# Attention phase: storage for the reciprocal softmax denominators in the ring's output entries

A Trainium2 kernel in raw Bass, reviewed for correctness before it was run.

## The reference

~~~python
import numpy as np
import jax
import jax.numpy as jnp
def _softmax(x, axis=-1):
    return jax.nn.softmax(x, axis=axis)
def _gelu(x):
    return jax.nn.gelu(x, approximate=True)
def _silu(x):
    return jax.nn.silu(x)
def _sigmoid(x):
    return jax.nn.sigmoid(x)
def _layernorm(x, axis=-1, eps=1e-05):
    m = jnp.mean(x, axis=axis, keepdims=True)
    v = jnp.var(x, axis=axis, keepdims=True)
    return (x - m) / jnp.sqrt(v + eps)
def _scatter_add(tgt, idx, src, axis=0):
    return tgt.at[idx].add(src)
def _segment_sum(src, seg, n):
    return jax.ops.segment_sum(src, seg, n)
kernel_name = 'mk_macaron_d1_jaxref_r8_1388b2'
def setup_inputs(seed: int=0):
    np.random.seed(seed)
    _w = jnp.asarray
    def _L0_attn_setup():
        import jax, jax.numpy as jnp
        import numpy as np
        N_EMBED = 128
        N_HEADS = 16
        HEAD_SIZE = N_EMBED // N_HEADS
        key = jax.random.key(seed)
        ks = jax.random.split(key, 9)
        d = N_EMBED
        s = 1.0 / np.sqrt(d)
        return {'x': jax.random.normal(ks[0], (2, 256, d), dtype=jnp.float32), 'Wq': jax.random.uniform(ks[1], (d, d), jnp.float32, -s, s), 'bq': jax.random.uniform(ks[2], (d,), jnp.float32, -s, s), 'Wk': jax.random.uniform(ks[3], (d, d), jnp.float32, -s, s), 'bk': jax.random.uniform(ks[4], (d,), jnp.float32, -s, s), 'Wv': jax.random.uniform(ks[5], (d, d), jnp.float32, -s, s), 'bv': jax.random.uniform(ks[6], (d,), jnp.float32, -s, s), 'Wo': jax.random.uniform(ks[7], (d, d), jnp.float32, -s, s), 'bo': jax.random.uniform(ks[8], (d,), jnp.float32, -s, s)}
    _L0_attn_in = _L0_attn_setup()
    def _L0_ffn_setup():
        import jax, jax.numpy as jnp
        import numpy as np
        B, S, D, F, E = (8, 128, 128, 512, 8)
        EPS = 1e-05
        key = jax.random.key(seed)
        ks = jax.random.split(key, 4)
        s = 0.02
        return {'input_features': jax.random.normal(ks[0], (B, S, D), jnp.float32), 'centroids': jax.random.normal(ks[1], (E, D), jnp.float32) * 0.1, 'ln_g': jnp.ones((E, D), jnp.float32), 'ln_b': jnp.zeros((E, D), jnp.float32), 'w1': jax.random.normal(ks[2], (E, D, F), jnp.float32) * s, 'b1': jnp.zeros((E, F), jnp.float32), 'w2': jax.random.normal(ks[3], (E, F, D), jnp.float32) * s, 'b2': jnp.zeros((E, D), jnp.float32)}
    _L0_ffn_in = _L0_ffn_setup()
    _d = {'L0_attn_x': _L0_attn_in['x'], 'L0_attn_Wq': _L0_attn_in['Wq'], 'L0_attn_bq': _L0_attn_in['bq'], 'L0_attn_Wk': _L0_attn_in['Wk'], 'L0_attn_bk': _L0_attn_in['bk'], 'L0_attn_Wv': _L0_attn_in['Wv'], 'L0_attn_bv': _L0_attn_in['bv'], 'L0_attn_Wo': _L0_attn_in['Wo'], 'L0_attn_bo': _L0_attn_in['bo'], 'L0_ffn_centroids': _L0_ffn_in['centroids'], 'L0_ffn_ln_g': _L0_ffn_in['ln_g'], 'L0_ffn_ln_b': _L0_ffn_in['ln_b'], 'L0_ffn_w1': _L0_ffn_in['w1'], 'L0_ffn_b1': _L0_ffn_in['b1'], 'L0_ffn_w2': _L0_ffn_in['w2'], 'L0_ffn_b2': _L0_ffn_in['b2']}
    _x0 = _d['L0_attn_x']
    _d['L0_attn_x'] = jax.random.normal(jax.random.fold_in(jax.random.key(seed), 1), (4, 1024, 128), dtype=_x0.dtype)
    del _x0
    return _d
def reference(L0_attn_x, L0_attn_Wq, L0_attn_bq, L0_attn_Wk, L0_attn_bk, L0_attn_Wv, L0_attn_bv, L0_attn_Wo, L0_attn_bo, L0_ffn_centroids, L0_ffn_ln_g, L0_ffn_ln_b, L0_ffn_w1, L0_ffn_b1, L0_ffn_w2, L0_ffn_b2):
    def _L0_attn_ref(x, Wq, bq, Wk, bk, Wv, bv, Wo, bo):
        import jax, jax.numpy as jnp
        import numpy as np
        N_EMBED = 128
        N_HEADS = 16
        HEAD_SIZE = N_EMBED // N_HEADS
        B, T, D = x.shape
        H, Hd = (N_HEADS, HEAD_SIZE)
        q = (x @ Wq + bq).reshape(B, T, H, Hd).transpose(0, 2, 1, 3)
        k = (x @ Wk + bk).reshape(B, T, H, Hd).transpose(0, 2, 1, 3)
        v = (x @ Wv + bv).reshape(B, T, H, Hd).transpose(0, 2, 1, 3)
        scores = jnp.einsum('bhqd,bhkd->bhqk', q, k) * Hd ** (-0.5)
        causal = jnp.tril(jnp.ones((T, T), dtype=bool))
        scores = jnp.where(causal[None, None], scores, -jnp.inf)
        probs = jax.nn.softmax(scores, axis=-1)
        out = jnp.einsum('bhqk,bhkd->bhqd', probs, v)
        out = out.transpose(0, 2, 1, 3).reshape(B, T, D)
        return out @ Wo + bo
    def _L0_ffn_ref(input_features, centroids, ln_g, ln_b, w1, b1, w2, b2):
        import jax, jax.numpy as jnp
        import numpy as np
        B, S, D, F, E = (8, 128, 128, 512, 8)
        EPS = 1e-05
        x = input_features.reshape(-1, D)
        aff = jax.lax.stop_gradient(x @ centroids.T)
        eid = jnp.argmax(aff, axis=-1)
        alpha = jax.nn.sigmoid(jnp.sum(x * centroids[eid], axis=-1, keepdims=True))
        mu = jnp.mean(x, axis=-1, keepdims=True)
        var = jnp.mean((x - mu) ** 2, axis=-1, keepdims=True)
        xn = (x - mu) * jax.lax.rsqrt(var + EPS)
        xln = xn * ln_g[eid] + ln_b[eid]
        onehot = jax.nn.one_hot(eid, E, dtype=x.dtype)
        ffn = jnp.zeros_like(x)
        for e in range(E):
            h = jax.nn.relu(xln @ w1[e] + b1[e])
            ffn = ffn + onehot[:, e:e + 1] * (h @ w2[e] + b2[e])
        out = x + alpha * ffn
        return out.reshape(input_features.shape)
    x = L0_attn_x
    x = x + 0.5 * _L0_ffn_ref(_layernorm(x, axis=-1), L0_ffn_centroids, L0_ffn_ln_g, L0_ffn_ln_b, L0_ffn_w1, L0_ffn_b1, L0_ffn_w2, L0_ffn_b2)
    x = x + _L0_attn_ref(_layernorm(x, axis=-1), L0_attn_Wq, L0_attn_bq, L0_attn_Wk, L0_attn_bk, L0_attn_Wv, L0_attn_bv, L0_attn_Wo, L0_attn_bo)
    x = x + 0.5 * _L0_ffn_ref(_layernorm(x, axis=-1), L0_ffn_centroids, L0_ffn_ln_g, L0_ffn_ln_b, L0_ffn_w1, L0_ffn_b1, L0_ffn_w2, L0_ffn_b2)
    return x
_drawn_inputs = setup_inputs
def setup_inputs(seed=0):
    import zlib
    import numpy as np
    out = dict(_drawn_inputs(seed))
    spreads = {'L0_ffn_ln_g': (1.0, 0.6),
     'L0_ffn_ln_b': (0.0, 0.8),
     'L0_ffn_b1': (0.0, 0.545),
     'L0_ffn_b2': (0.0, 0.1)}
    factors = {'L0_attn_Wq': 6.24,
     'L0_attn_bq': 8.0,
     'L0_attn_Wk': 6.267,
     'L0_attn_bk': 64.0,
     'L0_attn_Wv': 2.82,
     'L0_attn_bv': 2.72}
    for name, (base, spread) in spreads.items():
        noise = np.random.default_rng([zlib.crc32(name.encode()), seed]).standard_normal(out[name].shape)
        drawn = base * np.exp(spread * noise) if base else spread * noise
        out[name] = jnp.asarray(drawn.astype(out[name].dtype))
    for name, factor in factors.items():
        out[name] = (out[name] * factor).astype(out[name].dtype)
    return out
~~~

## The kernel before

This version failed with a data race:

~~~text
RaceCondition: Single-core race (core 0)
WRITE(a_rden) without proper synchronization with prior op READ(a_rden) which is DVE instruction #1331, but this WRITE is only synchronized with DVE instructions through #1330.
Prior Instruction I-5276 : DVE TensorTensor wait:S[a_rden_ready]>=33 out=[dt.float32@att_sb_set+4192:[[5120, 128], [128, 4], [1, 32]]] in=[dt.float32@psum_set+512:[[4096, 128], [32, 16], [1, 8]], dt.float32@a_rden_set:[[16, 128], [1, 16], [0, 8]]] op=AluOpType.mult  update:S[a_ring_empty]++1
Current Instruction I-5278 : DVE Reciprocal wait:S[a_ring_full]>=679 out=[dt.float32@a_rden_set:[[16, 128], [1, 16]]] in=[dt.float32@psum_set+8:[[4096, 128], [32, 16]]]  update:S[a_rden_ready]++1
~~~

Parts that the change does not touch are left out, as marked.

~~~python
import numpy as np
import concourse.bass as bass
from concourse import mybir
from concourse.alu_op_type import AluOpType as ALU
from contextlib import ExitStack
F32 = mybir.dt.float32
BF16 = mybir.dt.bfloat16
I32 = mybir.dt.int32
ACT = mybir.ActivationFunctionType
AX = mybir.AxisListType
B, T, D = 4, 1024, 128
H, HD = 16, 8
F, E = 512, 8
P = 128
N = B * T
NT = N // P
TB = T // P
FC = F // P
SLOTS = (N + E * (P - 1)) // P
SLOTS += SLOTS % 2
TRASH = N
EPS = 1e-5
BIG = -1.0e30
LOWEST = -3.0e38
GH = 4
NG = H // GH
TERMS = 6 * HD
MROWS = 3
SCALE = HD ** -0.5
QW = T // 2
HT = TB // 2
# ... lines 32 to 50 left out
def setup_phase(nc, sh, a):
    with ExitStack() as ctx:
        sem = lambda n: ctx.enter_context(nc.semaphore(n))
# ... lines 54 to 56 left out
        cgb = ctx.enter_context(nc.sbuf_tensor("su_cgb_rows", [3 * E, D], F32))
# ... lines 58 to 149 left out
def route_phase(nc, sh, f):
    with ExitStack() as ctx:
        sem = lambda n: ctx.enter_context(nc.semaphore(f"r{f}_{n}"))
        sb = lambda n, s, d: ctx.enter_context(nc.sbuf_tensor(f"r{f}_{n}", s, d))
# ... lines 154 to 310 left out
def expert_phase(nc, sh, f):
    with ExitStack() as ctx:
        sem = lambda n: ctx.enter_context(nc.semaphore(f"e{f}_{n}"))
        sb = lambda n, s, d: ctx.enter_context(nc.sbuf_tensor(f"e{f}_{n}", s, d))
        NX = 4
# ... lines 316 to 329 left out
        GROUPS = SLOTS // NX
# ... lines 331 to 448 left out
def combine_phase(nc, sh, f, out=None):
    with ExitStack() as ctx:
        sem = lambda n: ctx.enter_context(nc.semaphore(f"c{f}_{n}"))
# ... lines 452 to 454 left out
        def _(sp):
            src = sh.ys_dram[0:N, :].rearrange("(t p) d -> p t d", p=P)
            for g in range(NT // 4):
                sp.dma_start(sh.xn[:, 4 * g:4 * g + 4, :], src[:, 4 * g:4 * g + 4, :]).then_inc(back[g], 16)
            if out is not None:
                dst = out.rearrange("b (t p) d -> p (b t) d", p=P)
                for g in range(NT // 4):
                    sp.wait_ge(x_ready, g + 1)
                    sp.dma_start(dst[:, 4 * g:4 * g + 4, :], sh.x[:, 4 * g:4 * g + 4, :]).then_inc(stored, 16)
                sp.wait_ge(stored, 16 * (NT // 4))
        @blk.vector
        def _(dve):
            for g in range(NT // 4):
                dve.wait_ge(back[g], 16)
                for t in range(4 * g, 4 * g + 4):
                    ins = nc.vector.scalar_tensor_tensor(out=sh.y[:, t, :], in0=sh.xn[:, t, :],
                                                         scalar=sh.alpha[:, t:t + 1], in1=sh.y[:, t, :],
                                                         op0=ALU.mult, op1=ALU.add)
                ins.then_inc(mixed, 1)
                dve.wait_ge(mixed, g + 1)
                nc.vector.scalar_tensor_tensor(out=sh.x[:, 4 * g:4 * g + 4, :].rearrange("p t d -> p (t d)"),
                                               in0=sh.y[:, 4 * g:4 * g + 4, :].rearrange("p t d -> p (t d)"),
                                               scalar=0.5,
                                               in1=sh.x[:, 4 * g:4 * g + 4, :].rearrange("p t d -> p (t d)"),
                                               op0=ALU.mult, op1=ALU.add).then_inc(x_ready, 1)
def qkv_phase(nc, sh):
    with ExitStack() as ctx:
        sem = lambda n: ctx.enter_context(nc.semaphore("q_" + n))
        sb = lambda n, s, d: ctx.enter_context(nc.sbuf_tensor("q_" + n, s, d))
        dve_step, var_ready, rstd_ready, stats_done = sem("dve_step"), sem("var_ready"), sem("rstd_ready"), sem("stats_done")
        z_ready, zT_ps, zT_ready = sem("z_ready"), sem("zT_ps"), sem("zT_ready")
        qk_ps, v_ps, v_ready = sem("qk_ps"), sem("v_ps"), sem("v_ready")
        full_ready, first_ready = sem("full_ready"), sem("first_ready")
        rest_ready, parts_ready = sem("rest_ready"), sem("parts_ready")
        parts_stored = [sem(f"parts_stored{k}") for k in range(2)]
        zT = [sb(f"zT{k}", [P, 4 * P], F32) for k in range(2)]
        full = [sb(f"full{k}", [P, 4 * P], F32) for k in range(2)]
        rest = [sb(f"rest{k}", [P, 4 * P], F32) for k in range(2)]
        parts = [sb(f"parts{k}", [P, 3, 4 * P], BF16) for k in range(2)]
        ps_z, ps_qk, ps_v = sh.bank[0:2], sh.bank[2:4], sh.bank[4]
        G = NT // 4
        blk = ctx.enter_context(nc.Block())
        @blk.vector
        def _(dve):
            link = serial(dve, dve_step)
            norm_stats(nc, dve, sh, sh.x, NT, stats_done)
            dve.wait_ge(stats_done, NT // 4)
            norm_finish(nc, link, sh)
            nc.vector.tensor_scalar_add(sh.tmp_b[:], sh.tmp_b[:], EPS).then_inc(var_ready, 1)
            dve.wait_ge(rstd_ready, 1)
            norm_apply(nc, dve, link, sh, sh.x, sh.y, NT, z_ready)
            with dve.Fori(0, G) as g:
                for n in range(2):
                    if n == 1:
                        dve.wait_ge(v_ps, g + 1)
                        nc.vector.tensor_tensor(sh.v[:, bass.ds(g * 4, 4), :],
                                                ps_v[:].rearrange("p (t d) -> p t d", d=D),
                                                sh.bvbc[:].rearrange("p (o d) -> p o d", o=1)
                                                .to_broadcast([P, 4, D]), ALU.add).then_inc(v_ready, 1)
                    dve.wait_ge(full_ready, g * 2 + n + 1)
                    dve.wait_ge(first_ready, g * 2 + n + 1)
                    nc.vector.tensor_tensor(rest[n][:], full[n][:], parts[n][:, 0, :], ALU.subtract) \
                      .then_inc(rest_ready, 1)
                    dve.wait_ge(rest_ready, g * 4 + n * 2 + 1)
                    nc.vector.tensor_copy(parts[n][:, 1, :], rest[n][:]).then_inc(rest_ready, 1)
                    dve.wait_ge(rest_ready, g * 4 + n * 2 + 2)
                    nc.vector.tensor_tensor(parts[n][:, 2, :], rest[n][:], parts[n][:, 1, :], ALU.subtract) \
                      .then_inc(parts_ready, 1)
        @blk.gpsimd
        def _(pool):
            pool.wait_ge(var_ready, 1)
            nc.gpsimd.tensor_tensor(sh.rstd[:], sh.tmp_b[:], sh.neg_half[:], ALU.pow).then_inc(rstd_ready, 1)
        @blk.scalar
        def _(act):
            act.wait_ge(zT_ps, 1)
            nc.scalar.activation(zT[0][:], ps_z[0][:], ACT.Copy).then_inc(zT_ready, 1)
            def qk_read(g, n):
                act.wait_ge(qk_ps, g * 2 + n + 1)
                if g:
                    act.wait_ge(parts_ready, 2 * g + n - 1)
                nc.scalar.activation(full[n][:], ps_qk[n][:], ACT.Identity, bias=sh.bqk[:, n:n + 1]) \
                  .then_inc(full_ready, 1)
                if g:
                    act.wait_ge(parts_stored[n], 48 * g)
                nc.scalar.activation(parts[n][:, 0, :], ps_qk[n][:], ACT.Identity, bias=sh.bqk[:, n:n + 1]) \
                  .then_inc(first_ready, 1)
            for g in range(G):
                qk_read(g, 0)
                if g < G - 1:
                    act.wait_ge(zT_ps, g + 2)
                    nc.scalar.activation(zT[(g + 1) % 2][:], ps_z[(g + 1) % 2][:], ACT.Copy).then_inc(zT_ready, 1)
                qk_read(g, 1)
        @blk.sync
        def _(sp):
            for g in range(G):
                b, half = g // 2, g % 2
                for n in range(2):
                    sp.wait_ge(parts_ready, 2 * g + n + 1)
                    for part in range(3):
                        row = HD * (part if n == 0 else 2 - part)
                        sp.dma_start((sh.q_dram, sh.k_dram)[n][b, :, row:row + HD, half * QW:(half + 1) * QW],
                                     parts[n][:, part, :]).then_inc(parts_stored[n], 16)
            for n in range(2):
                sp.wait_ge(parts_stored[n], 48 * G)
        @blk.tensor
        def _(pe):
            def transposes(g):
                pe.wait_ge(z_ready, g + 1)
                for j in range(4):
                    ins = nc.tensor.transpose(ps_z[g % 2][:, j * P:(j + 1) * P], sh.y[:, 4 * g + j, :], sh.ident[:])
                ins.then_inc(zT_ps, 1)
            transposes(0)
            for g in range(G):
                pe.wait_ge(zT_ready, g + 1)
                for n, name in enumerate(("Wq", "Wk")):
                    if g:
                        pe.wait_ge(first_ready, 2 * g + n - 1)
                    nc.tensor.matmul(ps_qk[n][:], sh.w[name][:], zT[g % 2][:], start=True, stop=True) \
                      .then_inc(qk_ps, 1)
                    if n == 0 and g < G - 1:
                        transposes(g + 1)
                if g:
                    pe.wait_ge(v_ready, g)
                for j in range(4):
                    ins = nc.tensor.matmul(ps_v[:, j * D:(j + 1) * D], zT[g % 2][:, j * P:(j + 1) * P],
                                           sh.w["Wv"][:], start=True, stop=True)
                ins.then_inc(v_ps, 1)
def maximum_units(half):
    t0 = HT * half
    rows = []
    for par in range(2):
        pair = (par, par + 2)
        row = [[(h, t, 0, 4)] for h in pair for t in range(t0, t0 + HT) if half]
        row += [[(h, t0 + 2, t0, 2), (h, t0 + 3, t0, 2)] for h in pair]
        row += [[(h, t0 + i, t0 + i, 1) for i in range(HT)] for h in pair]
        row.append([(h, t0 + i + 1, t0 + i, 1) for h in pair for i in (0, 2)])
        rows.append(row)
    return [u for both in zip(*rows) for u in both]
def attention_phase(nc, sh):
    low, high = maximum_units(0), maximum_units(1)
    prologue_ring = [("S", u) for u in low + high]
    prologue_ring.insert(len(low) + 3, ("M", 0))
    step_ring = list(prologue_ring)
    step_ring.insert(3, ("M", 1))
    step_ring.insert(9, ("E", 0))
    step_ring.insert(14, ("E", 1))
    NPRO, NRING = len(prologue_ring), len(step_ring)
    assert NRING % 2 == 0
    segments = [[(0, 0, 512)], [(1, 128, 384), (3, 384, 128)], [(0, 512, 512)], [(2, 256, 256), (6, 768, 256)],
                [(1, 512, 512)], [(2, 512, 512)], [(3, 512, 512)], [(4, 512, 512)], [(5, 640, 384), (7, 896, 128)]]
    NU = len(segments)
    FIRST_HIGH, LAST_LOW = 2, 3
    share = [(NRING * u // NU, NRING * (u + 1) // NU) for u in range(NU)]
    with ExitStack() as ctx:
        sem = lambda n: ctx.enter_context(nc.semaphore("a_" + n))
        sb = lambda n, s, d: ctx.enter_context(nc.sbuf_tensor("a_" + n, s, d))
        op_loaded = [sem(f"op_loaded{g}") for g in range(NG)]
        neg_max_loaded = [sem(f"neg_max_loaded{h}") for h in range(2)]
        neg_max_stored = [sem(f"neg_max_stored{h}") for h in range(2)]
        ring_full, ring_empty = sem("ring_full"), sem("ring_empty")
        split_step, split_ready, neg_maxT_ready, rden_ready = sem("split_step"), sem("split_ready"), sem("neg_maxT_ready"), sem("rden_ready")
        scores_ready, probs_ready = sem("scores_ready"), sem("probs_ready")
        o_low_done, o_high_done, o_low_read, o_high_read = sem("o_low_done"), sem("o_high_done"), sem("o_low_read"), sem("o_high_read")
        v_aug_ready, bias_added = sem("v_aug_ready"), sem("bias_added")
        q_op = [sb(f"q_op{g}", [P, 2, T], BF16) for g in range(NG)]
        neg_max = sb("neg_max", [P, 2, GH, HT], F32)
        remain = sb("remain", [P, 2, GH, HT], F32)
        split = sb("split", [P, 2, GH, MROWS, HT], BF16)
        neg_maxT = [sb(f"neg_maxT{h}", [GH * MROWS * HT, P], BF16) for h in range(2)]
        probs = [sb(f"probs{k}", [P, 2, 2, QW], F32) for k in range(2)]
        rden = sb("rden", [P, HT * GH], F32)
        k_op, v_aug = sh.k_op, sh.v_aug
        nm_dram = [nc.dram_tensor(f"neg_max_dram{h}", (GH, MROWS, HT * P), BF16, kind="Internal").ap()
                   for h in range(2)]
        ring_bank, scores, o_bank = sh.bank[0:2], sh.two_banks[1:3], sh.bank[6:8]
        blk = ctx.enter_context(nc.Block())
        ADDED = P // 4
        @blk.sync
        def _(sp):
            def load_ops(b, g):
                for par in range(2):
                    for src, dst, skip in ((sh.q_dram, q_op[g], 0), (sh.k_dram, k_op[g], HD)):
                        rows = src[bass.ds(b, 1), g * GH:(g + 1) * GH, :, :] \
                            .rearrange("o (s r) d t -> r d (o s) t", r=2)[par]
                        at = 64 * par
                        for n, first in ((3, 0), (2, skip), (1, 2 * skip)):
                            sp.dma_start(dst[at:at + n * HD, :, :], rows[first:first + n * HD]) \
                              .then_inc(op_loaded[g], 16)
                            at += n * HD
            def move_max(group, g, half):
                sp.wait_ge(neg_maxT_ready, group * 2 + half + 1)
                sp.dma_start(nm_dram[half].rearrange("h m (t q) -> (h m t) q", q=P), neg_maxT[half][:]) \
                  .then_inc(neg_max_stored[half], 16)
                sp.wait_ge(neg_max_stored[half], group * 16 + 16)
                for par in range(2):
                    at = 64 * par + TERMS
                    sp.dma_start(q_op[g][at:at + MROWS, :, half * QW:(half + 1) * QW],
                                 nm_dram[half].rearrange("(s r) m q -> r m s q", r=2)[par]) \
                      .then_inc(neg_max_loaded[half], 16)
            load_ops(0, 0)
            load_ops(0, 1)
            move_max(0, 0, 0)
            with sp.Fori(0, B) as b:
                for g in range(NG):
                    n = b * NG + g
                    move_max(n, g, 1)
                    if g < NG - 2:
                        load_ops(b, g + 2)
                    else:
                        load_ops((b + 1) % B, g - (NG - 2))
                    move_max(n + 1, (g + 1) % NG, 0)
            for g in range(NG):
                sp.wait_ge(op_loaded[g], 16 * 12 * (B + (g < 2)))
            sp.wait_ge(neg_max_loaded[0], 32 * (B * NG + 1))
            sp.wait_ge(neg_max_loaded[1], 32 * B * NG)
        @blk.gpsimd
        def _(pool):
            def augment(b, g):
                nc.gpsimd.tensor_copy(v_aug[g % 2][:, :, :, 0:HD],
                                      sh.v[:, bass.ds(b * TB, TB), g * GH * HD:(g + 1) * GH * HD]
                                      .rearrange("p t (h d) -> p t h d", d=HD)).then_inc(v_aug_ready, 1)
            augment(0, 0)
            augment(0, 1)
            nc.gpsimd.tensor_tensor(sh.x[:], sh.x[:], sh.bobc[:].rearrange("p (o d) -> p o d", o=1)
                                    .to_broadcast([P, NT, D]), ALU.add).then_inc(bias_added, 1)
            with pool.Fori(0, B) as b:
                for g in range(NG):
                    pool.wait_ge(o_high_done, b * NG + g + 1)
                    if g < NG - 2:
                        augment(b, g + 2)
                    else:
                        augment((b + 1) % B, g - (NG - 2))
        @blk.scalar
        def _(act):
            with act.Fori(0, B) as b:
                for g in range(NG):
                    n = b * NG + g
                    for u in range(NU):
                        for pair in range(2):
                            act.wait_ge(scores_ready, (n * NU + u) * 2 + pair + 1)
                            nc.scalar.activation(probs[(g * NU + u) % 2][:, pair, :, :].rearrange("p h q -> p (h q)"),
                                                 scores[pair], ACT.Exp, scale=SCALE).then_inc(probs_ready, 1)
                        if u == LAST_LOW + 2:
                            act.wait_ge(o_low_done, n + 1)
                            nc.scalar.activation(sh.o_sb[:, 0:QW], o_bank[0], ACT.Copy).then_inc(o_low_read, 1)
                    act.wait_ge(o_high_done, n + 1)
                    nc.scalar.activation(sh.o_sb[:, QW:T], o_bank[1], ACT.Copy).then_inc(o_high_read, 1)
        @blk.vector
        def _(dve):
            flat = sh.block_max[:].rearrange("p h t j -> p (h t j)")
            def places(unit):
                h, t, j, width = unit[0]
                if width == 4:
                    return sh.block_max[:, h, t, j:j + 4]
                if width == 2:
                    return sh.block_max[:, h, t:t + 2, j:j + 2]
                first = t * TB + j
                if unit[2][0] == h:
                    return flat[:, h * TB * TB + first:h * TB * TB + first + 3 * (TB + 1) + 1:TB + 1]
                both = flat.rearrange("p (s r x) -> p s r x", r=2, x=TB * TB)[:, :, h % 2, :]
                return both[:, :, first:first + 2 * (TB + 1) + 1:2 * (TB + 1)]
            def split_max(group, half):
                done = (group * 2 + half) * 4
                keys = HT * (half + 1)
                nm, rm = neg_max[:, half], remain[:, half]
                part = lambda i: split[:, half, :, i, :]
                nc.vector.tensor_reduce(nm, sh.block_max[:, :, HT * half:HT * half + HT, 0:keys], axis=AX.X,
                                        op=ALU.max, negate=True).then_inc(split_step, 1)
                dve.wait_ge(split_step, done + 1)
                nc.vector.tensor_copy(part(0), nm).then_inc(split_step, 1)
                dve.wait_ge(split_step, done + 2)
                nc.vector.tensor_tensor(rm, nm, part(0), ALU.subtract).then_inc(split_step, 1)
                dve.wait_ge(split_step, done + 3)
                nc.vector.tensor_copy(part(1), rm).then_inc(split_step, 1)
                dve.wait_ge(split_step, done + 4)
                nc.vector.tensor_tensor(part(2), rm, part(1), ALU.subtract).then_inc(split_ready, 1)
            def empty(kind, what, count, at, group, slot, cols, n):
                bank = ring_bank[at % 2]
                dve.wait_ge(ring_full, count + 1)
                if kind == "S":
                    nc.vector.tensor_reduce(places(what), bank.rearrange("p (a q) -> p a q", q=P), axis=AX.X,
                                            op=ALU.max).then_inc(ring_empty, 1)
                elif kind == "M":
                    dve.wait_ge(neg_max_stored[what], group * 16)
                    nc.vector.tensor_copy(neg_maxT[what][:], bank.bitcast(BF16)[0:GH * MROWS * HT, 0:P]) \
                      .then_inc(neg_maxT_ready, 1)
                    dve.wait_ge(neg_maxT_ready, group * 2 + what + 1)
                    dve.sem_inc(ring_empty, 1)
                else:
                    heads = bank.rearrange("p (t h c) -> p t h c", h=GH, c=ADDED)
                    recip = rden[:].rearrange("p (t h) -> p t h", h=GH)
                    nc.vector.reciprocal(recip, heads[:, :, :, HD]).then_inc(rden_ready, 1)
                    dve.wait_ge(rden_ready, 2 * n + what + 1)
                    nc.vector.tensor_tensor(sh.att[:, bass.ds(slot * TB + what * HT, HT), cols:cols + GH * HD]
                                            .rearrange("p t (h d) -> p t h d", d=HD),
                                            heads[:, :, :, 0:HD],
                                            rden[:].rearrange("p (t h o) -> p t h o", h=GH, o=1)
                                            .to_broadcast([P, HT, GH, HD]), ALU.mult).then_inc(ring_empty, 1)
            def empty_all(entries, first, at, group, own, slot, cols, n):
                seen = 0
                for i, (kind, what) in enumerate(entries):
                    whose = own if (kind, what) == ("M", 1) else group
                    empty(kind, what, first + i, at + i, whose, slot, cols, n)
                    seen += kind == "S"
                    if kind == "S" and seen in (len(low), len(low) + len(high)):
                        dve.wait_ge(ring_empty, first + i + 1)
                        split_max(group, int(seen > len(low)))
            empty_all(prologue_ring, 0, 0, 0, None, 0, 0, 0)
            with dve.Fori(0, B) as b:
                for g in range(NG):
                    n = b * NG + g
                    slot, cols = (b + 1, (g - 1) * GH * HD) if g else (b + 0, (NG - 1) * GH * HD)
                    empty_all(step_ring, n * NRING + NPRO, NPRO, n + 1, n, slot, cols, n)
            for i in range(2):
                empty("E", i, NPRO + B * NG * NRING + i, NPRO + i, None, B, (NG - 1) * GH * HD, B * NG)
        @blk.tensor
        def _(pe):
            def fill(kind, what, count, at, group, g, loads, n):
                bank = ring_bank[at % 2]
                if not (isinstance(count, int) and count < 2):
                    pe.wait_ge(ring_empty, count - 1)
                if kind == "S":
                    pe.wait_ge(op_loaded[g], loads)
                    col = 0
                    diagonal = what[0][1] == what[0][2]
                    for i, (h, t, j, width) in enumerate(what):
                        rows = slice(64 * (h % 2), 64 * (h % 2) + TERMS)
                        ins = nc.tensor.matmul(bank[:, col:col + width * P], q_op[g][rows, h // 2, t * P:(t + 1) * P],
                                               k_op[g][rows, h // 2, j * P:(j + width) * P], start=(i == 0),
                                               stop=(i == len(what) - 1 and not diagonal))
                        col += width * P
                    if diagonal:
                        ins = nc.tensor.matmul(bank, sh.identb[:], sh.mask_qk[:].rearrange("p a q -> p (a q)"),
                                               start=False, stop=True)
                elif kind == "M":
                    pe.wait_ge(split_ready, group * 2 + what + 1)
                    ins = nc.tensor.transpose(bank.bitcast(BF16)[0:GH * MROWS * HT, 0:P],
                                              split[:, what].rearrange("p h m t -> p (h m t)"), sh.identb[:])
                else:
                    pe.wait_ge((o_low_read, o_high_read)[what], n)
                    for j in range(HT):
                        ins = nc.tensor.transpose(bank[:, j * P:(j + 1) * P],
                                                  sh.o_sb[:, what * QW + j * P:what * QW + (j + 1) * P], sh.ident[:])
                ins.then_inc(ring_full, 1)
            def score_pair(n, g, u, pair):
                if u:
                    pe.wait_ge(probs_ready, (n * NU + u) * 2 + pair - 1)
                diagonal = [q0 == kt * P for kt, q0, width in segments[u]]
                for r in range(2):
                    rows = slice(64 * r, 64 * r + TERMS + MROWS)
                    col = r * QW
                    for i, (kt, q0, width) in enumerate(segments[u]):
                        ins = nc.tensor.matmul(scores[pair][:, col:col + width],
                                               k_op[g][rows, pair, kt * P:(kt + 1) * P],
                                               q_op[g][rows, pair, q0:q0 + width], start=(i == 0),
                                               stop=(i == len(segments[u]) - 1 and not any(diagonal)))
                        col += width
                for r in range(2):
                    col = r * QW
                    for i, (kt, q0, width) in enumerate(segments[u]):
                        if diagonal[i]:
                            ins = nc.tensor.matmul(scores[pair][:, col:col + P], sh.identb[:], sh.mask_kq[:],
                                                   start=False, stop=not any(diagonal[i + 1:]))
                        col += width
                ins.then_inc(scores_ready, 1)
            def products(n, g, u):
                pe.wait_ge(probs_ready, (n * NU + u) * 2 + 2)
                if u == 0:
                    pe.wait_ge(v_aug_ready, n + 1)
                    pe.wait_ge(o_low_read, n)
                if u == FIRST_HIGH:
                    pe.wait_ge(o_high_read, n)
                col = 0
                for kt, q0, width in segments[u]:
                    half = q0 // QW
                    last_kt = HT * (half + 1) - 1
                    at = q0 % QW
                    stop = (half == 0 and u == LAST_LOW) or (half == 1 and u == NU - 1 and kt == last_kt)
                    for h in range(GH):
                        ins = nc.tensor.matmul(o_bank[half][ADDED * h:ADDED * (h + 1), at:at + width],
                                               v_aug[g % 2][:, kt, h, :],
                                               probs[(g * NU + u) % 2][:, h // 2, h % 2, col:col + width],
                                               start=(kt == 0), stop=stop, tile_position=(0, ADDED * h))
                    col += width
                    if u == LAST_LOW and half == 0:
                        ins.then_inc(o_low_done, 1)
                if u == NU - 1:
                    ins.then_inc(o_high_done, 1)
            for i, (kind, what) in enumerate(prologue_ring):
                fill(kind, what, i, i, 0, 0, 16 * 12, 0)
            with pe.Fori(0, B) as b:
                for g in range(NG):
                    n = b * NG + g
                    loads = (b + 1 + (g == NG - 1)) * (16 * 12)
                    for u in range(NU):
                        if u == 0:
                            pe.wait_ge(neg_max_loaded[0], n * 32 + 32)
                        if u == FIRST_HIGH:
                            pe.wait_ge(neg_max_loaded[1], n * 32 + 32)
                        for pair in range(2):
                            score_pair(n, g, u, pair)
                        for i in range(*share[u]):
                            kind, what = step_ring[i]
                            own = (kind, what) == ("M", 1)
                            fill(kind, what, n * NRING + (NPRO + i), NPRO + i, n if own else n + 1, (g + 1) % NG,
                                 loads, n)
                        if u:
                            products(n, g, u - 1)
                    products(n, g, NU - 1)
            for i in range(2):
                fill("E", i, NPRO + B * NG * NRING + i, NPRO + i, None, None, None, B * NG)
def projection_phase(nc, sh):
    with ExitStack() as ctx:
        sem = lambda n: ctx.enter_context(nc.semaphore("p_" + n))
        attT_ps, attT_ready, proj_ps, x_ready = sem("attT_ps"), sem("attT_ready"), sem("proj_ps"), sem("x_ready")
        attT = [ctx.enter_context(nc.sbuf_tensor(f"p_attT{k}", [P, 4 * P], F32)) for k in range(2)]
        ps_t, ps_o = sh.bank[0:2], sh.bank[2:4]
        G = NT // 4
        blk = ctx.enter_context(nc.Block())
        @blk.tensor
        def _(pe):
            def transposes(g):
                for j in range(4):
                    ins = nc.tensor.transpose(ps_t[g % 2][:, j * P:(j + 1) * P], sh.att[:, TB + 4 * g + j, :],
                                              sh.ident[:])
                ins.then_inc(attT_ps, 1)
            transposes(0)
            for g in range(G):
                if g < G - 1:
                    transposes(g + 1)
                pe.wait_ge(attT_ready, g + 1)
                if g >= 2:
                    pe.wait_ge(x_ready, g - 1)
                for j in range(4):
                    ins = nc.tensor.matmul(ps_o[g % 2][:, j * D:(j + 1) * D], attT[g % 2][:, j * P:(j + 1) * P],
                                           sh.w["Wo"][:], start=True, stop=True)
                ins.then_inc(proj_ps, 1)
        @blk.scalar
        def _(act):
            for g in range(G):
                act.wait_ge(attT_ps, g + 1)
                nc.scalar.activation(attT[g % 2][:], ps_t[g % 2], ACT.Copy).then_inc(attT_ready, 1)
        @blk.vector
        def _(dve):
            for g in range(G):
                dve.wait_ge(proj_ps, g + 1)
                xg = sh.x[:, 4 * g:4 * g + 4, :].rearrange("p t d -> p (t d)")
                nc.vector.tensor_tensor(xg, ps_o[g % 2], xg, ALU.add).then_inc(x_ready, 1)
def build(nc, a, out):
    with ExitStack() as ctx:
        sh = Shared()
        sb = lambda n, s, d: ctx.enter_context(nc.sbuf_tensor(n, s, d))
        psum = ctx.enter_context(nc.psum_tensor("psum", [P, 8 * 512], F32))
        sh.bank = [psum[:, 512 * i:512 * (i + 1)] for i in range(8)]
        sh.two_banks = [psum[:, 1024 * i:1024 * (i + 1)] for i in range(4)]
        sh.act_loads = ctx.enter_context(nc.semaphore("act_loads"))
        sh.x, sh.y, sh.v = [sb(n, [P, NT, D], F32) for n in ("x_sb", "y_sb", "v_sb")]
        sh.att = sb("att_sb", [P, (B + 1) * TB, D], F32)
        sh.xn = sh.att[:, 0:NT, :]
        sh.w = {n: sb(n + "_sb", [D, D], F32) for n in ("Wq", "Wk", "Wv", "Wo")}
        sh.bqk, sh.bvbc, sh.bobc = sb("bqk", [P, 2], F32), sb("bv_bc", [P, D], F32), sb("bo_bc", [P, D], F32)
        sh.w1, sh.w2 = sb("w1_sb", [P, E, F], F32), sb("w2_sb", [P, E, FC, D], F32)
        sh.b1bc, sh.b2bc = sb("b1_bc", [P, E * F], F32), sb("b2_bc", [P, E * D], F32)
        sh.cgbT = sb("cgbT", [P, 3 * E], F32)
        sh.ident, sh.identb = sb("ident", [P, P], F32), sb("identb", [P, P], BF16)
        sh.before, sh.onesb = sb("before", [P, P], BF16), sb("onesb", [P, P], BF16)
        sh.mask_qk, sh.mask_kq = sb("mask_qk", [P, 4, P], BF16), sb("mask_kq", [P, P], BF16)
# ... lines 922 to 930 left out
        sh.slot_expert = sb("slot_expert", [P, SLOTS], I32)
        sh.block_max = sb("block_max", [P, GH, TB, TB], F32)
        sh.k_op = [sb(f"k_op{g}", [P, 2, T], BF16) for g in range(NG)]
        sh.v_aug = [sb(f"v_aug{k}", [P, TB, GH, P // 4], F32) for k in range(2)]
        sh.o_sb = sb("o_sb", [P, T], F32)
        sh.q_dram, sh.k_dram = [nc.dram_tensor(n, (B, H, 3 * HD, T), BF16, kind="Internal").ap()
                                for n in ("q_dram", "k_dram")]
        sh.xn_dram = nc.dram_tensor("xn_dram", (N, D), F32, kind="Internal").ap()
        sh.ys_dram = nc.dram_tensor("ys_dram", (N + SLOTS * P, D), F32, kind="Internal").ap()
# ... lines 940 to 949 left out
_INS = {"x": "L0_attn_x", "Wq": "L0_attn_Wq", "bq": "L0_attn_bq", "Wk": "L0_attn_Wk", "bk": "L0_attn_bk",
# ... lines 951 to 953 left out
def kernel(**inputs):
# ... lines 955 to 958 left out
    for short, name in _INS.items():
        arrays[f"in_{short}"] = np.ascontiguousarray(inputs[name])
        args[short] = nc.dram_tensor(f"in_{short}", arrays[f"in_{short}"].shape, F32, kind="ExternalInput").ap()
    out = nc.dram_tensor("out", (B, T, D), F32, kind="ExternalOutput").ap()
# ... lines 963 to 965 left out
~~~

## The change

The attention phase normalises each head's output on the Vector engine by taking reciprocals of the denominators into a small SBUF buffer, then multiplying the transposed PSUM bank by them into `sh.att`. The change gives each query half its own buffer, `rden[0]` and `rden[1]`, selected by `what`. The reciprocal for the high half then need not wait for the multiply of the low half, even when the two "E" entries follow each other directly after the loop. Semaphores, counts and ring order stay as they were.

~~~diff
--- before.py
+++ after.py
@@ -621,9 +621,9 @@
         remain = sb("remain", [P, 2, GH, HT], F32)
         split = sb("split", [P, 2, GH, MROWS, HT], BF16)
         neg_maxT = [sb(f"neg_maxT{h}", [GH * MROWS * HT, P], BF16) for h in range(2)]
         probs = [sb(f"probs{k}", [P, 2, 2, QW], F32) for k in range(2)]
-        rden = sb("rden", [P, HT * GH], F32)
+        rden = [sb(f"rden{h}", [P, HT * GH], F32) for h in range(2)]
         k_op, v_aug = sh.k_op, sh.v_aug
         nm_dram = [nc.dram_tensor(f"neg_max_dram{h}", (GH, MROWS, HT * P), BF16, kind="Internal").ap()
                    for h in range(2)]
         ring_bank, scores, o_bank = sh.bank[0:2], sh.two_banks[1:3], sh.bank[6:8]
@@ -741,15 +741,15 @@
                     dve.wait_ge(neg_maxT_ready, group * 2 + what + 1)
                     dve.sem_inc(ring_empty, 1)
                 else:
                     heads = bank.rearrange("p (t h c) -> p t h c", h=GH, c=ADDED)
-                    recip = rden[:].rearrange("p (t h) -> p t h", h=GH)
+                    recip = rden[what][:].rearrange("p (t h) -> p t h", h=GH)
                     nc.vector.reciprocal(recip, heads[:, :, :, HD]).then_inc(rden_ready, 1)
                     dve.wait_ge(rden_ready, 2 * n + what + 1)
                     nc.vector.tensor_tensor(sh.att[:, bass.ds(slot * TB + what * HT, HT), cols:cols + GH * HD]
                                             .rearrange("p t (h d) -> p t h d", d=HD),
                                             heads[:, :, :, 0:HD],
-                                            rden[:].rearrange("p (t h o) -> p t h o", h=GH, o=1)
+                                            rden[what][:].rearrange("p (t h o) -> p t h o", h=GH, o=1)
                                             .to_broadcast([P, HT, GH, HD]), ALU.mult).then_inc(ring_empty, 1)
             def empty_all(entries, first, at, group, own, slot, cols, n):
                 seen = 0
                 for i, (kind, what) in enumerate(entries):
~~~

## The check

The check is the build for the chip, then a run in the instruction-level simulator with its race detector on. The run must end, and the outputs must be finite and agree with the reference within bounds. The ways it can end:

A. it passes
B. a data race: two accesses to the same memory (SBUF, PSUM or DRAM) that nothing orders, a PSUM bank conflict among them
C. a semaphore race: a wait that different increments can meet, or an increment or clear that is not ordered with a wait and can change what the wait sees
D. deadlock or hang: instructions wait on each other for ever, whether the build finds the cycle, the simulator stops, or the run times out
E. NaN or inf turns up in an output or on the way
F. wrong values: finite, but they differ from the reference by more than the check allows
G. a read of memory that was never written or still holds another tile's data, or an access out of bounds
H. the build refuses the kernel: no space, an operand or instruction that the hardware rules do not allow, or a check of the builder such as low-precision accumulation
I. the chip stops the program with an error

## The review, before the run

**The reported race.** `maximum_units(0)` gives 10 units and `maximum_units(1)` gives 26. So `NPRO` is 37, `NRING` is 40, and the last two entries have counts 37 + 16·40 = 677 and 678. The reported wait `ring_full>=679` is therefore the final `empty("E", 1, ...)`.

PE fills entry c after `pe.wait_ge(ring_empty, count - 1)`, which proves only entries up to c-2 emptied. Entry 678's reciprocal is thus unordered with entry 677's multiply, which still read the single `rden`. Inside the loop the "E" entries sit at 9 and 14, far enough apart for the ring to order them.

**After the change.**
- Entry 677 writes and reads `rden[0]`; entry 678 writes and reads `rden[1]`.
- The previous user of each buffer is the same half in step 15, counts 37 + 15·40 + 9 = 646 and 651. The ring proves both complete well before 677 and 678.
- In the loop, reuse of each half is 40 entries apart.
- Both uses were changed, `recip = rden[what][:]` and the broadcast operand. No other use of `rden` remains, and `what` is the Python integer 0 or 1 in this branch.

**Same-engine read after write.** The multiply waits `rden_ready >= 2 * n + what + 1`. There are 32 increments in the loop and 2 after it; the last waits are 33 and 34. Only the Vector engine increments it, in order.

**The rest of the last pair.**
- Banks: `at` is 37 and 38, so banks 1 and 0. `NRING` is even, so parity agrees with the loop.
- Destination: slot 4 gives `sh.att` tiles 32–35 and 36–39 of 40, columns 96–127. These are disjoint and in bounds.
- PE's last fills wait `o_low_read` and `o_high_read` at 16; ACT makes 16 of each.

**Space and shapes.** The change adds 64 bytes per partition. The visible shared tensors come to about 155 KiB and attention's own to about 33 KiB, against roughly 208 KiB usable on trn2 (the Trainium skill, "SBUF — State Buffer"). The hidden tensors would need about 20 KiB to matter. Tile shapes and access patterns are unchanged.

**DMA at phase end.** Each `load_ops` issues 12 DMAs. Groups 0 and 1 load five times, the others four, matching `16 * 12 * (B + (g < 2))`. The `neg_max_loaded` waits match 17 and 16 moves. Nothing is in flight when the buffers are freed.

**Code the earlier run had not reached.** It stopped at the last ring entry, so projection and the second FFN are not covered by it.
- Projection, `ps_t`: `transposes(g + 1)` reuses the bank of g-1, already covered by `attT_ready >= g` one trip earlier.
- `attT`: ACT waits for `attT_ps` of group g, issued after the matmuls of g-2 on in-order PE.
- `ps_o`: reuse is guarded by `x_ready >= g - 1`.
- `sh.att` and `sh.x` cross a Block boundary. `sh.v` crossed one the same way without a report, since its last `v_ready` has no waiter inside the block.
- Final `combine_phase`: each store waits `x_ready`, and the end waits 16·8 on `stored`. The merged `(b t)` view matches 32 tiles.
- Route and expert run the first FFN's code again. Their bodies are hidden, so stale tables on the second pass cannot be excluded by reading.

**Numerics of attention.** The q rows (q0 q1 q2, q0 q1, q0) against the k rows (k2 k1 k0, k1 k0, k0) give the six leading products. The negated maximum enters as three bf16 rows. The segments cover every causal block once, and `start=(kt == 0)` opens each half over all 512 columns. Slots shift by one batch, and projection reads from `TB` on. The maximum blocks cover the whole lower triangle; the unwritten upper blocks rely on hidden initialisation. The change alters no arithmetic.

**Least trust:** the second FFN pass, because its code is not shown and the failed run never reached it; final values come next.

A 0.87, B 0.03, C 0.01, D 0.01, E 0.01, F 0.05, G 0.01, H 0.01, I 0.00

Forecast: A.

## The result

The version passed the check.

## Why

**What the earlier run decides.** The version with one `rden` failed, and the diff alters only that buffer and its two uses. The new version passed. Together the two runs tie the reported race to the sharing of one buffer.

The printed instructions fix the place. The multiply waits `S[a_rden_ready]>=33`, which is `2 * n + what + 1` with n = 16 and `what` = 0. The reciprocal waits `S[a_ring_full]>=679`, which is entry 678. The multiply's output at `att_sb_set+4192` is 32·128 + 96, tile 32 and column 96. All three belong to the two "E" entries after the loop.

**Why the ring did not order that pair.** PE fills entry c after `pe.wait_ge(ring_empty, count - 1)`. This proves that entries up to c-2 were emptied. The reciprocal of entry 678 was therefore ordered behind entry 676 and not behind the multiply of entry 677. The report agrees that the multiply is not covered: synchronized through #1330, while the multiply is #1331.

**Why the loop was clean with one buffer.** `step_ring` holds "E" at 9 and 14. The two are 5 entries apart, and the next step's low one comes 35 entries after the high one. Any distance of 2 or more is ordered by the ring.

**Why two buffers are enough.** Entry 677 uses `rden[0]` and entry 678 uses `rden[1]`. The last earlier users are entries 646 and 651 of the sixteenth step, so the distances are 31 and 27. Inside the loop each half returns after 40 entries.

**Read after write within an entry.** `dve.wait_ge(rden_ready, 2 * n + what + 1)` still stands between reciprocal and multiply. Each entry increments once, 34 in all, and the last two waits are 33 and 34. The wait is needed: the Trainium skill, "VectorE: DVE Perf Modes", says that program order on this engine does not make a result visible to the next instruction.

**The PSUM bank.** The increment of `ring_empty` is on the multiply, the later of the entry's two reads of `heads`. PE can refill the bank only after it. The banks of 677 and 678 are 1 and 0, as the operands `psum_set+512` and `psum_set+8` of the two printed instructions show.

**Slips that would have broken it (not run).**
- Choosing the buffer by the parity of the step instead of by `what` would put both last entries in one buffer, and the same race would remain.
- Indexing the reciprocal by `what` but the multiply always by 0 would scale the high half by the low half's denominators. The values would be finite and wrong.
- Leaving the second use as `rden[:]` would give a Python list, which has no `rearrange`, and the build would stop.

**What is not settled.** The earlier report shows a missing order. It does not show that any value came out wrong. The pass shows that projection and the second FFN hold under this check, but does not say by how much the outputs stayed inside the bounds.

## On a chip

The pass does not show the kernel's error on silicon, where the exponential comes from ScalarE's tables; the Trainium skill, "ScalarE: Activation LUTs", gives up to 165 ULP for it as measured on trn2 over inputs in [1, 2), a range that the scores less their maximum do not fall in. Whether the simulator evaluates those same tables, and whether the old single-buffer order would have corrupted a value on the chip, rests on nothing shown.

## The review in hindsight

The forecast was right. The deciding step was to turn `ring_full>=679` into entry 678 and then to read the PE wait exactly: it "proves only entries up to c-2 emptied". That explains both why the loop's entries at 9 and 14 were safe and why only the adjacent pair at the end failed.

The review then checked the new buffers against their previous users, 646 and 651, and did not stop at the pair in the report. It also confirmed that both uses of `rden` carry the index.

It named the second FFN pass as the place of least trust, because its code is not shown and the failed run had ended before it, and it noted that route and expert run the first FFN's code again. That was a fair weighing.

One check could have been closed harder. The slot and column of the last pair were derived from the code, while the printed `att_sb_set+4192` and the two PSUM offsets already confirmed the tile and column of entry 677 and the banks of both entries.

## What to carry to other kernels

When a ring of k buffers orders entry c only behind entry c-k, any scratch that all entries share needs some other order between entries fewer than k apart. Check the entries after the loop separately, since they may stand closer together than inside it, as the failed run showed. When scratch is split to cure such a race, index it by what differs between the colliding entries, change every use, and find the last earlier user of each copy. A same-engine reader still needs a wait that covers the writer, or an explicit drain.
